# A change to a kernel

A Trainium2 kernel in raw Bass. Each change is traced through the code before it is run; then its result is given, and at the end why.

## The inputs

From the reference program:

~~~python
kernel_name = 'mk_sandwich_d4_jaxref_r8_18dee2'
~~~

The reference program's inputs, by name, type and shape:

~~~text
L0_attn_x: float32 [8, 256, 128]
L0_attn_qkv_w: float32 [128, 384]
L0_attn_qkv_b: float32 [384]
L0_attn_out_w: float32 [128, 128]
L0_attn_out_b: float32 [128]
L0_ffn_sg: float32 [352, 128]
L0_ffn_su: float32 [352, 128]
L0_ffn_sd: float32 [128, 352]
L0_ffn_rg: float32 [7, 352, 128]
L0_ffn_ru: float32 [7, 352, 128]
L0_ffn_rd: float32 [7, 128, 352]
L0_ffn_wr: float32 [7, 128]
L0_ffn_rb: float32 [7]
L1_attn_w_qkv: float32 [128, 384]
L1_attn_w_out: float32 [128, 128]
L1_attn_b_out: float32 [128]
L1_ffn_Wp1: float32 [128, 128]
L1_ffn_bp1: float32 [128]
L1_ffn_Wp2: float32 [128, 8]
L1_ffn_bp2: float32 [8]
L1_ffn_W1: float32 [8, 128, 256]
L1_ffn_b1: float32 [8, 256]
L1_ffn_W2: float32 [8, 256, 128]
L1_ffn_b2: float32 [8, 128]
L1_ffn_Wo: float32 [128, 128]
L1_ffn_bo: float32 [128]
L2_attn_Wq: float32 [128, 1024]
L2_attn_Wk: float32 [128, 256]
L2_attn_Wv: float32 [128, 256]
L2_attn_Wpost: float32 [1024, 128]
L2_ffn_Wp1: float32 [128, 128]
L2_ffn_bp1: float32 [128]
L2_ffn_Wp2: float32 [128, 8]
L2_ffn_bp2: float32 [8]
L2_ffn_W1: float32 [8, 128, 256]
L2_ffn_b1: float32 [8, 256]
L2_ffn_W2: float32 [8, 256, 128]
L2_ffn_b2: float32 [8, 128]
L2_ffn_Wo: float32 [128, 128]
L2_ffn_bo: float32 [128]
L3_attn_Wq: float32 [128, 128]
L3_attn_Wk: float32 [128, 128]
L3_attn_Wv: float32 [128, 128]
L3_attn_Wo: float32 [128, 128]
L3_ffn_centroid: float32 [8, 128]
L3_ffn_Wg: float32 [8, 128, 342]
L3_ffn_bg: float32 [8, 342]
L3_ffn_W1: float32 [8, 128, 342]
L3_ffn_b1: float32 [8, 342]
L3_ffn_W2: float32 [8, 342, 128]
L3_ffn_b2: float32 [8, 128]
~~~

## The kernel

This version passes the check below. Parts that the changes do not touch are left out, as marked.

~~~python
from contextlib import ExitStack
import math
import numpy as np
import concourse.bass as bass
from concourse import mybir
F32 = mybir.dt.float32
F32R = mybir.dt.float32r
U32 = mybir.dt.uint32
I32 = mybir.dt.int32
BF16 = mybir.dt.bfloat16
ALU = mybir.AluOpType
ACT = mybir.ActivationFunctionType
AX = mybir.AxisListType.X
P = 128
SEQS = 8
SEQ = 256
T = SEQ // P
TILES = SEQS * T
NH = 16
NG = 4
HG = NH // NG
# ... lines 22 to 25 left out
D64 = 64
# ... lines 27 to 36 left out
        self.sem, self.per = sem, per
# ... lines 38 to 46 left out
        self.sem, self.sig, self.per, self.n = sem, Signal(sem, per), per, 0
# ... lines 48 to 102 left out
        self.ps = ctx.enter_context(nc.psum_tensor(f"{name}_banks", [P, 8, BANK], F32))
    def sb(self, name, shape, dt=F32):
        return self.ctx.enter_context(self.nc.sbuf_tensor(f"{self.name}_{name}", shape, dt))
    def sem(self, name):
        self.sems.append(self.nc.alloc_semaphore(name=f"{self.name}_{name}"))
        return self.sems[-1]
# ... lines 109 to 116 left out
    def sb(self, name, shape, dt=F32):
        self.at = (self.at + 31) // 32 * 32
        tile = self.nc.alloc_sbuf_tensor_at(f"{self.prefix}_{name}", shape, dt, offset=self.at)
        self.at += 4 * math.prod(shape[1:])
        assert self.at <= self.end, (name, self.at, self.end)
        return tile
# ... lines 123 to 155 left out
        last = norm.apply(nc, j, f[:, j, :], f[:, j, :])
# ... lines 157 to 159 left out
        last = nc.vector.tensor_tensor(x[:, tile0 + j, :], x[:, tile0 + j, :], f[:, j, :], ALU.add)
# ... lines 161 to 163 left out
        self.sem, self.n = sem, 0
# ... lines 165 to 171 left out
        self.nc, self.st, self.g, self.n, self.a = nc, st, g, n, g.ahead
# ... lines 173 to 208 left out
    def __init__(self, nc, st, g, key, done, y, yT, hT, rT, f, t, banks, turn_banks=2, nav_banks=2,
                 together=((0, 1), (2, 3), (4,), (5,), (6,), (7,))):
        self.nav_banks, self.together = nav_banks, together
        self.nc, self.st, self.g, self.x, self.loaded, self.turn_banks = nc, st, g, g.x, g.loaded[key], turn_banks
# ... lines 213 to 363 left out
        before = i + 1 - self.turn_banks if i < SEQS - 1 else i
# ... lines 365 to 409 left out
def attention8(nc, g, layer, key, prefetch=None, background=None, spare=None, ffn_key=None, experts_dram=None,
# ... lines 411 to 413 left out
    S = 2 * HS
    SCALE = float(D8) ** -0.5
    DV = D8 + 1
    COLS = 32
# ... lines 418 to 420 left out
    with ExitStack() as ctx:
        st = Stage(nc, ctx, f"a{layer}")
        ps = st.ps
# ... lines 424 to 438 left out
        rowmax = [st.sb(f"rowmax{k}", [P, T, NH]) for k in range(2)]
        mrow = [st.sb(f"mrow{h}", [2 * NG, SEQ], F32R) for h in range(2)]
# ... lines 441 to 463 left out
        mrow_placed = [st.sem(f"mrow_placed{h}") for h in range(2)]
        steps = Count(st.sem("dve_steps"))
        Q_HI, Q_LO, K_HI, K_LO = (4 * k for k in range(4))
        valid = range(SEQS)
# ... lines 468 to 485 left out
        def bank_max(i, u):
            return 4 if i == 0 and u % 2 == 1 else 2
# ... lines 488 to 500 left out
        def _(sp):
            if prefetch:
                prefetch(sp)
            def place(i, h):
                sp.wait_ge(mrow_ready, 2 * i + h + 1)
                for jj in range(2):
                    r = 32 * (2 * pair(i, h) + jj) + ROWS
                    sp.dma_start(QT[i % 3][r:r + 1, :, :].bitcast(F32),
                                 mrow[h][NG * jj:NG * jj + NG, :].bitcast(F32)).then_inc(mrow_placed[h], 16)
# ... lines 510 to 618 left out
        def _(dve):
# ... lines 620 to 639 left out
            def maxima(i, u):
# ... lines 641 to 823 left out
        def _(act):
# ... lines 825 to 867 left out
            def row(i, h):
                act.wait_ge(max_ps, 2 * i + h + 1)
                if i >= 1:
                    act.wait_ge(mrow_placed[h], 32 * i)
                nc.scalar.activation(mrow[h][:, :], ps[0:2 * NG, h, 0:SEQ], ACT.Copy,
                                     scale=-1.0).then_inc(mrow_ready, 1)
            def step(s, u):
                ip, i1, i2, i3 = s - 1, s - 2, s - 3, s - 4
# ... lines 876 to 894 left out
                if u == MV and ip in valid and rope:
# ... lines 896 to 900 left out
                    nc.scalar.activation(V[ip % 4][:, :, :, 0:D8],
                                         ps[:, 0, 0:SEQ].rearrange("p (t h d) -> p t h d", t=T, h=NH),
                                         ACT.Copy).then_inc(v_ready, 1)
# ... lines 904 to 914 left out
                if u == MO and i3 in valid:
# ... lines 916 to 918 left out
                    nc.scalar.activation(cxT[:, :], ps[:, 7, 0:SEQ], ACT.Copy).then_inc(cxT_ready, 1)
# ... lines 920 to 955 left out
        def _(pe):
# ... lines 957 to 963 left out
            def scores(i1, i2, u):
# ... lines 965 to 967 left out
                if i2 in valid:
                    if k == 0:
                        pe.wait_ge(mrow_placed[h], 32 * (i2 + 1))
                    if S * i2 + u:
                        pe.wait_ge(exp_done, S * i2 + u)
                if i1 in valid:
                    if u == 0:
                        pe.wait_ge(stack_ready, 4 * (i1 + 1))
                    if i1 == 0 and u >= 2:
                        pe.wait_ge(rowmax_ready, u - 1)
                    if i1 >= 1:
                        pe.wait_ge(rowmax_ready, S * i1 + u)
# ... lines 980 to 983 left out
                for b in range(4):
                    if i2 in valid:
# ... lines 986 to 996 left out
                        if b == (3 if causal and k == 2 else 1):
                            last.then_inc(sT_ps, 1)
# ... lines 999 to 1016 left out
            def values(i, h, unit):
# ... lines 1018 to 1020 left out
                if kt == 0:
# ... lines 1022 to 1025 left out
                    pe.wait_ge(v_ready, i + 1)
# ... lines 1027 to 1069 left out
            def row_maxima(i, h):
                pe.wait_ge(rowmax_ready, S * i + (h + 1) * HS)
                j = 2 * pair(i, h)
                for t in range(T):
                    last = nc.tensor.transpose(ps[0:2 * NG, h, t * P:(t + 1) * P], rowmax[i % 2][:, t, HG * j:HG * j + 2 * HG],
                                               g.ident[:, :])
                last.then_inc(max_ps, 1)
            def step(s, u):
                ip, i1, i2, i3 = s - 1, s - 2, s - 3, s - 4
# ... lines 1079 to 1098 left out
                if u == 1 and ip in valid:
                    pe.wait_ge(yT_ready, ip + 1)
                    if i2 in valid:
                        pe.wait_ge(mrow_ready, 2 * i2 + 2)
# ... lines 1103 to 1114 left out
                if u == HS and i1 in valid:
                    pe.wait_ge(v_ready, min(ip + 1, SEQS))
# ... lines 1117 to 1121 left out
                if ip in valid:
                    if 0 in stacks(u) and s == (3 if causal else 2):
                        busy(4, 7)
                    for n in stacks(u):
# ... lines 1126 to 1132 left out
                        if n == 1:
                            pe.wait_ge(v_ready, ip + 1)
                            if i1 in valid:
                                pe.wait_ge(mrow_ready, 2 * i1 + 1)
# ... lines 1137 to 1162 left out
            def ffn_step(s, u):
                if s == LASTS + 3 and 1 <= u <= 6:
                    if u == 1:
                        pe.wait_ge(mrow_ready, 2 * SEQS)
# ... lines 1167 to 1175 left out
            for s in range(SLOTS):
                for u in range(S):
# ... lines 1178 to 1187 left out
                    elif n and s == SEQS + 1:
                        pe.wait_ge(mrow_ready, 2 * (s - 3) + 2)
# ... lines 1190 to 1247 left out
    def sb(name, shape, dt=F32R):
        return ctx.enter_context(nc.sbuf_tensor(f"e{layer}_{name}", shape, dt))
# ... lines 1250 to 1327 left out
def experts(nc, g, layer, key, w, mix=None, out=None):
# ... lines 1329 to 1340 left out
    with ExitStack() as ctx:
        st = Stage(nc, ctx, f"m{layer}")
        ps = st.ps
# ... lines 1344 to 1347 left out
        place = st.sb("place", [P, 2, TILES], I32)
# ... lines 1349 to 1365 left out
        before = st.sb("before", [P, NE, NE])
# ... lines 1367 to 1495 left out
        def _(pool):
# ... lines 1497 to 1530 left out
            for kind, r, *t in events:
# ... lines 1532 to 1554 left out
                if kind == "combine":
                    if not by_distance:
                        pool.wait_ge(parts_loaded[r], 32)
                        a = parts[r]
                        nc.gpsimd.tensor_tensor(a[:, 0, :, :], a[:, 0, :, :], a[:, 1, :, :], ALU.add).then_inc(sum_ready, 1)
# ... lines 1560 to 1563 left out
        def _(dve):
# ... lines 1565 to 1588 left out
            def moments(k, r, src, done):
# ... lines 1590 to 1598 left out
                nc.vector.tensor_scalar(var[k][:, tiles(r)], mv[k][:, tiles(r), 1], EPS, None, ALU.add).then_inc(done, 1)
# ... lines 1600 to 1650 left out
            def scores(r):
# ... lines 1652 to 1665 left out
                nc.vector.tensor_tensor(score[k][:, :, :], logits.rearrange("p (t e) -> p t e", t=RT),
                                        bc, ALU.add).then_inc(logits_read, 1)
# ... lines 1668 to 1707 left out
            def share(r):
# ... lines 1709 to 1719 left out
                else:
                    nc.vector.tensor_scalar(yrow[0][:, tiles(r), P + 1], th[k][:, :], -0.5, 0.5, ALU.mult, ALU.add)
                    nc.vector.tensor_scalar(yrow[1][:, tiles(r), P + 1], th[k][:, :], 0.5, 0.5, ALU.mult,
                                            ALU.add).then_inc(share_ready, 1)
            def spots(r):
# ... lines 1725 to 1732 left out
                nc.vector.tensor_tensor(spot[:, :, :], rank,
                                        region[:, :].rearrange("p (o e) -> p o e", o=1).to_broadcast([P, G, NE]),
                                        ALU.add).then_inc(rank_read, 1)
# ... lines 1736 to 1749 left out
            def block_table(k, first, ready):
# ... lines 1751 to 1755 left out
                expert, row = of_block[:, 0:1], of_block[:, 1:2]
# ... lines 1757 to 1761 left out
                nc.vector.tensor_scalar(block_map[k][:, 1:2], row, float(E * TILES), None, ALU.min).then_inc(ready, 1)
# ... lines 1763 to 1798 left out
            def results(i):
                kind, b = work[i]
                o = ps[:, out_bank(i), 0:2 * P]
                if kind == "shared":
                    dve.wait_ge(second_ready, i + 1)
                    nc.vector.tensor_tensor(shared[:, b, :], o[:, 0:P], shared[:, b, :], ALU.add).then_inc(result_ready, 1)
                    return
                dve.wait_ge(second_ready, i + 1)
                if by_distance:
                    if b >= RB:
                        dve.wait_ge(result_sent[b % RB], 16 * (b // RB))
                    nc.vector.scalar_tensor_tensor(result[b % RB][:, :], o[:, 0:P], yb[b % YB][:, P + 1:P + 2],
                                                   second[i % 2][:, :], ALU.mult, ALU.add).then_inc(result_ready, 1)
                else:
                    nc.vector.tensor_tensor(result[b % RB][:, :], o[:, 0:P], result[b % RB][:, :], ALU.add).then_inc(
                        result_ready, 1)
            def combine(r):
                a = parts[r]
                if by_distance:
                    dve.wait_ge(parts_loaded[r], 32)
                    nc.vector.tensor_tensor(a[:, 0, :, :], a[:, 0, :, :], a[:, 1, :, :], ALU.add).then_inc(f_ready, 1)
                else:
# ... lines 1821 to 1823 left out
                    nc.vector.tensor_tensor(a[:, 0, :, :], a[:, 0, :, :], shared[:, tiles(r), :], ALU.add).then_inc(f_ready, 1)
# ... lines 1825 to 1833 left out
            def added(r, ready, n, j0, j1):
                dve.wait_ge(ready, n)
                some = slice(r * RT + j0, r * RT + j1)
                nc.vector.tensor_tensor(x[:, some, :], x[:, some, :], parts[r][:, 1, j0:j1, :], ALU.add).then_inc(x_done, 1)
# ... lines 1838 to 1843 left out
            for n, (kind, r, *_) in enumerate(events):
# ... lines 1845 to 1869 left out
                if kind == "c_res":
                    dve.wait_ge(c_f_ready, r + 1)
                    nc.vector.tensor_tensor(x[:, tiles(r), :], x[:, tiles(r), :],
                                            cf[:, :].rearrange("p (t d) -> p t d", t=RT), ALU.add).then_inc(c_x_done, 1)
# ... lines 1874 to 1921 left out
        def _(act):
            def high(e):
# ... lines 1924 to 1930 left out
                nc.scalar.activation(down[0:r, 2, 0, :], raw_rest, ACT.Copy).then_inc(hi_ready, 1)
# ... lines 1932 to 1937 left out
            def high_y(i):
# ... lines 1939 to 1941 left out
                nc.scalar.activation(y_hi[i % 3][:, :], ps[:, 4, 0:P], ACT.Copy).then_inc(y_hi_ready, 1)
# ... lines 1943 to 1947 left out
            def high_hT(i):
# ... lines 1949 to 1951 left out
                nc.scalar.activation(hT_hi[i % 2][:, :, :], ps[:, 5, 0:FC * P].rearrange("p (c t) -> p c t", c=FC),
                                     ACT.Copy).then_inc(hT_hi_ready, 1)
            def results(i):
# ... lines 1955 to 1957 left out
                if kind == "shared":
                    nc.scalar.activation(shared[:, b, :], o, ACT.Copy).then_inc(second_ready, 1)
                elif by_distance:
                    if i >= 2:
                        act.wait_ge(result_ready, i - 1)
                    nc.scalar.activation(second[i % 2][:, :], o, ACT.Copy, scale=yb[b % YB][:, P + 1:P + 2]).then_inc(
                        second_ready, 1)
                else:
                    if b >= RB:
                        act.wait_ge(result_sent[b % RB], 16 * (b // RB))
                    nc.scalar.activation(result[b % RB][:, :], o, ACT.Copy).then_inc(second_ready, 1)
            for kind, r, *_ in events:
                if kind == "c_norm":
# ... lines 1971 to 1973 left out
                    nc.scalar.activation(cyT[:, :], ps[:, 0, :], ACT.Copy).then_inc(c_yT_ready, 1)
                if kind == "c_proj":
                    act.wait_ge(c_qk_ps, r + 1)
                    nc.scalar.activation(cqk[r % 2][:, :, :].rearrange("p (b t) c -> p b (t c)", b=2), ps[:, 2:4, :],
                                         ACT.Copy).then_inc(c_qk_ready, 1)
# ... lines 1979 to 1981 left out
                    nc.scalar.activation(cvT[r % 2][:, :], ps[:, 1, :], ACT.Copy).then_inc(c_v_ready, 1)
# ... lines 1983 to 1990 left out
                if kind == "c_zn":
# ... lines 1992 to 1994 left out
                    nc.scalar.activation(ccT[:, :], ps[:, 5, :], ACT.Copy).then_inc(c_cx_ready, 1)
# ... lines 1996 to 2000 left out
                if kind == "norm":
# ... lines 2002 to 2004 left out
                    nc.scalar.activation(yT[r % 2][:, :], ps[:, 7, :], ACT.Copy).then_inc(yT_ready, 1)
                    act.wait_ge(y_ready, r + 1)
                    n = P - 1 if by_distance else P
                    nc.scalar.activation(yrow[1][:, tiles(r), 0:n], yrow[0][:, tiles(r), 0:n], ACT.Copy).then_inc(copied, 1)
                if kind == "gap":
# ... lines 2010 to 2014 left out
                    else:
                        nc.scalar.activation(th[r % 2][:, :], gap[r % 2][:, :], ACT.Tanh, scale=0.5).then_inc(th_ready, 1)
# ... lines 2017 to 2037 left out
        def _(pe):
# ... lines 2039 to 2096 left out
            def ranks(r):
# ... lines 2098 to 2101 left out
                if not by_distance and r + 1 < RUNS:
                    pe.wait_ge(yT_ready, r + 2)
# ... lines 2104 to 2120 left out
            def turn(i):
# ... lines 2122 to 2130 left out
                nc.tensor.transpose(ps[:, 4, 0:P], src, g.ident[:, :]).then_inc(t_ps, 1)
# ... lines 2132 to 2142 left out
            def turn_h(i):
# ... lines 2144 to 2148 left out
                for c in range(FC):
                    r = rows_of[c]
                    last = nc.tensor.transpose(ps[0:r, 5, c * P:(c + 1) * P], h[i % 2][:, c * P:c * P + r], g.ident[:, :])
                last.then_inc(hT_ps, 1)
            def down(i, e):
# ... lines 2154 to 2159 left out
                both = o.rearrange("p (k d) -> p k d", k=2)
                _, _, part = weights(e)
                for c in range(FC):
                    r = down_rows_of[c]
                    mm(both, hT_hi[i % 2][0:r, c, :], part[0:r, c, :, :], start=c == 0, stop=False)
# ... lines 2165 to 2175 left out
            for kind, r, *_ in events:
                if kind == "c_norm":
# ... lines 2178 to 2181 left out
                    for j in range(RT):
                        last = nc.tensor.transpose(ps[:, 0, j * P:(j + 1) * P],
                                                   cy[:, j * P:(j + 1) * P] if r else g.ahead["y"][:, j, :], g.ident[:, :])
# ... lines 2185 to 2193 left out
                if kind == "norm":
                    if not by_distance:
                        keep_busy((0, 3, 7, 3)[r], next_gate)
                    if r >= 1:
                        pe.wait_ge(yT_ready, r)
# ... lines 2199 to 2205 left out
                    for j in range(RT):
                        last = nc.tensor.transpose(ps[:, 7, j * P:(j + 1) * P], yrow[0][:, r * RT + j, 0:P], g.ident[:, :])
                    last.then_inc(yT_ps, 1)
                if kind == "router":
                    if not by_distance:
                        keep_busy((2, 0, 3, 3)[r], next_gate)
                    pe.wait_ge(yT_ready, r + 1)
# ... lines 2213 to 2246 left out
            if not by_distance:
                pe.wait_ge(out_rstd, RUNS - 1)
                for _ in range(14):
                    mm(ps[:, 0, 0:P], g.ident[:, :], g.ident[:, :], start=True, stop=True)
GQA = [("wq", NH * D64), ("wk", NG * D64), ("wv", NG * D64), ("wpost", NH * D64)]
def head_of(pair, h):
    return HG * (2 * (pair // HG) + h) + pair % HG
def grouped_attention_ffn(nc, g, key, head_rows_dram, w, last_loads, ffn_key, experts_dram):
    SCALE = float(D64) ** -0.5
    COLS = 32
    PAIRS = NH // 2
    S = PAIRS
    x = g.x
    with ExitStack() as ctx:
        st = Stage(nc, ctx, "a2")
        ps = st.ps
# ... lines 2263 to 2267 left out
        over = Overlay(nc, "a2", w["offset"], w["bytes"])
        Q, K = {"hi": {}, "lo": {}}, {"hi": {}, "lo": {}}
        for k in (2, 0, 1):
            for part in ("hi", "lo"):
                Q[part][k] = over.sb(f"q_{part}{k}", [P, PAIRS, SEQ], F32R)
            for part in ("hi", "lo"):
# ... lines 2274 to 2289 stand in the diff
        recip_rows = nc.dram_tensor("recip_rows", [2, HG, NG, SEQ], F32).ap()
        craw = [st.sb(f"craw{k}", [P, PAIRS, SEQ]) for k in range(2)]
        stats = {k: st.sb(f"{k}_stats", [P, SEQS, T, 6]) for k in ("in", "out")}
# ... lines 2293 to 2296 left out
        (in_var, in_rstd, y_ready, yT_ps, yT_ready, q_ps, q_hi, q_lo, k_ps, k_hi, k_lo, v_ps, v_ready) = (
            st.sem(n) for n in ("in_var", "in_rstd", "y_ready", "yT_ps", "yT_ready", "q_ps", "q_hi", "q_lo", "k_ps", "k_hi",
                                "k_lo", "v_ps", "v_ready"))
        (score_ps, rowmax_ready, max_ps, mrow_ready, sT_ps, exp_done, pv_ps, craw_ready, sums_ps, recip_ready, recip_out, factor_ready,
         cx_ready, out_ps, f_ready, out_var, out_rstd, fn_ready, x_done) = (st.sem(n) for n in (
             "score_ps", "rowmax_ready", "max_ps", "mrow_ready", "sT_ps", "exp_done", "pv_ps", "craw_ready", "sums_ps",
# ... lines 2303 to 2309 stand in the diff
        LAST = SEQS - 1
        def bank_q(i, n):
            return {0: (6, 1, 6, 7), 1: (6, 1, 6, 1)}.get(i, (0, 1, 1, 0))[n]
# ... lines 2313 to 2319 left out
        def bank_max(i, u):
            return 4 if i == 0 and u % 2 == 1 else 2
# ... lines 2322 to 2333 left out
                   lambda i: ps[:, 4 + i % 2, 0:SEQ]))
        block = ctx.enter_context(nc.Block())
        def halves(bank):
# ... lines 2337 to 2351 stand in the diff
                    sp.dma_start(recip_rows[i % 2, k, :, :], recip[COLS * k:COLS * k + NG, :]).then_inc(recip_out, 16)
                sp.wait_ge(recip_out, 16 * HG * (i + 1))
                if i >= 1:
                    sp.wait_ge(cx_ready, NG * i)
                for k in range(HG):
                    n, h = k // 2, k % 2
                    sp.dma_start(factor[D64 * h:D64 * h + D64, :, n, :],
                                 recip_rows[i % 2, k:k + 1, :, :].to_broadcast([D64, NG, SEQ])).then_inc(factor_ready, 16)
# ... lines 2360 to 2371 stand in the diff
            ffn.load_experts(sp, 1, experts_dram)
            ffn.load_experts(sp, 2, experts_dram)
            last_loads(sp, "plane")
            last_loads(sp, "down")
        @block.gpsimd
        def _(pool):
# ... lines 2378 to 2381 left out
            def low_first_q(n):
                pool.wait_ge(q_hi, n + 1)
                pool.wait_ge(q_raw, n + 1)
                nc.gpsimd.tensor_tensor(Q["lo"][0][:, 2 * n:2 * n + 2, :], first_raw("q", n), Q["hi"][0][:, 2 * n:2 * n + 2, :].bitcast(F32),
                                        ALU.subtract).then_inc(q_lo, 1)
# ... lines 2387 to 2391 left out
            def prologue():
                pool.sem_inc(in_rstd, 1)
                nc.gpsimd.memset(maxima[:, :, :, :].bitcast(F32), 0.0).then_inc(maxima_clear, 1)
# ... lines 2395 to 2398 left out
                low_first_q(2)
                low_first_q(3)
                in_power(2)
# ... lines 2402 to 2411 stand in the diff
                    key_halves(s - 3, u)
                if u == 1 and i0 in valid:
                    in_power(i0)
# ... lines 2415 to 2418 left out
                if u == 4 and i4 in valid:
                    pool.wait_ge(fn_ready, i4 + 1)
                    nc.gpsimd.tensor_tensor(x[:, T * i4:T * i4 + T, :], x[:, T * i4:T * i4 + T, :], f[i4 % 2][:, :, :],
                                            ALU.add).then_inc(x_done, 1)
# ... lines 2423 to 2458 left out
        def _(dve):
            def moments(k, i, src, done):
# ... lines 2461 to 2469 left out
                nc.vector.tensor_scalar(var[k][:, i, :], mv[k][:, i, :, 1], EPS, None, ALU.add).then_inc(done, 1)
            def constant_columns():
                nc.vector.memset(sum_cols[:, :, :], 0.0)
                nc.vector.memset(ones_raw[:, :], 0.0).then_inc(constants, 1)
                dve.wait_ge(constants, 1)
                for j in range(NG):
                    nc.vector.memset(sum_cols[:, j, :].rearrange("p (c r) -> p c r", r=NG)[:, :, j:j + 1], 1.0)
                nc.vector.memset(ones_raw[0:1, :], 1.0)
                nc.vector.memset(ones_raw[D64:D64 + 1, :], 1.0).then_inc(constants, 1)
                dve.wait_ge(constants, 2)
                nc.vector.tensor_copy(ones_row[:, :], ones_raw[:, :]).then_inc(constants, 1)
            def low_q(i, n):
                dve.wait_ge(q_hi, NG * i + n + 1)
                if n == 0 and i >= 3:
                    dve.wait_ge(sT_ps, S * (i - 2))
                o = Q["hi"][i % 3][:, 2 * n:2 * n + 2, :].bitcast(F32)
                nc.vector.tensor_tensor(Q["lo"][i % 3][:, 2 * n:2 * n + 2, :], halves(bank_q(i, n)), o,
                                        ALU.subtract).then_inc(q_lo, 1)
# ... lines 2488 to 2491 left out
            def normalised(i, n):
                if n == 0:
                    dve.wait_ge(factor_ready, 16 * HG * (i + 1))
# ... lines 2495 to 2497 left out
            def normalised_last(n):
                if n == 0:
                    dve.wait_ge(craw_ready, PAIRS * LAST + PAIRS)
                dve.wait_ge(factor_ps, n + 1)
# ... lines 2502 to 2508 stand in the diff
            def finished(s, u):
                ip, i3, i4 = s - 1, s - 4, s - 5
# ... lines 2511 to 2518 left out
                if u == 1 and i4 in valid:
# ... lines 2520 to 2523 left out
                    nc.vector.tensor_tensor(f[i4 % 2][:, :, :], o, y[i4 % 6][:, :, :], ALU.add).then_inc(f_ready, 1)
# ... lines 2525 to 2534 left out
                if u == 6 and ip in valid and ip >= 2:
# ... lines 2536 to 2538 left out
                    nc.vector.tensor_copy(V[ip % 3][:, :, :, :],
                                          ps[:, 0, :].rearrange("p (t g d) -> p t g d", t=T, g=NG)).then_inc(v_ready, 1)
                if u == 6 and i3 in valid and i3 < LAST - 1:
                    normalised(i3, 0)
                if u == 7 and i3 in valid and i3 < LAST - 1:
                    normalised(i3, 1)
# ... lines 2545 to 2553 stand in the diff
            def in_normed(i):
                dve.wait_ge(in_rstd, i + 1)
# ... lines 2556 to 2561 left out
            def prologue():
# ... lines 2563 to 2569 left out
                dve.wait_ge(q_lo, NG)
# ... lines 2571 to 2595 left out
            def ffn_step(s, u):
# ... lines 2597 to 2601 left out
                if s == LAST + 3:
                    if u == 0:
                        dve.wait_ge(sT_ps, S * (LAST - 1))
# ... lines 2605 to 2656 left out
        def _(act):
            def high_q(i, n):
                act.wait_ge(q_ps, NG * i + n + 1)
                if n == 0 and i >= 3:
                    act.wait_ge(sT_ps, S * (i - 2))
                nc.scalar.activation(Q["hi"][i % 3][:, 2 * n:2 * n + 2, :], halves(bank_q(i, n)), ACT.Copy).then_inc(q_hi, 1)
# ... lines 2663 to 2675 stand in the diff
                    act.wait_ge(v_ps, i)
                nc.scalar.activation(yT[:, :], ps[:, 0, SEQ:2 * SEQ], ACT.Copy).then_inc(yT_ready, 1)
            def value_rows(i):
                act.wait_ge(v_ps, i + 1)
                nc.scalar.activation(V[i][:, :, :, :], ps[:, bank_v(i), :].rearrange("p (t g d) -> p t g d", t=T, g=NG),
                                     ACT.Copy).then_inc(v_ready, 1)
            def exps(i, u):
# ... lines 2683 to 2689 stand in the diff
            def raw_q(n):
                nc.scalar.activation(first_raw("q", n), halves(bank_q(0, n)),
                                     ACT.Copy).then_inc(q_raw, 1)
            def raw_k():
                nc.scalar.activation(first_raw("k", 0), halves(bank_k(0)),
                                     ACT.Copy).then_inc(k_raw, 1)
            def prologue():
# ... lines 2697 to 2699 left out
                raw_q(0)
                high_q(0, 1)
                raw_k()
                raw_q(1)
# ... lines 2704 to 2714 stand in the diff
                exps(0, 0)
# ... lines 2716 to 2732 stand in the diff
                        high_q(ip, 1)
                    if u == 3:
                        high_q(ip, 2)
# ... lines 2736 to 2738 left out
            def to_sbuf(i, u):
# ... lines 2740 to 2742 left out
                nc.scalar.activation(craw[i % 2][:, u, :], ps[:, 6, 0:SEQ], ACT.Copy).then_inc(craw_ready, 1)
            def step(s, u):
                i2 = s - 3
                finished(s, u)
                if i2 in valid and (i2, u) != (0, 0):
                    exps(i2, u)
                i, v = (i2, u - 1) if u else (i2 - 1, S - 1)
# ... lines 2750 to 2787 left out
        def _(pe):
            mm = nc.tensor.matmul
            pe.wait_ge(loaded, 16)
            def busy(n, bank):
                for _ in range(n):
                    mm(ps[:, bank, 0:P], g.ident[:, :], g.ident[:, :], start=True, stop=True)
            busy(2, 1)
            def maxima_scores(i, u):
                m, p = u // HG, i % 3
# ... lines 2797 to 2803 left out
                if i >= 2 and u == 0:
                    pe.wait_ge(k_lo, i + 1)
                    pe.wait_ge(q_lo, NG * i + NG)
                b = bank_max(i, u)
                if i == 0 and u >= 2:
                    pe.wait_ge(rowmax_ready, u - 1)
                if i >= 1:
                    pe.wait_ge(rowmax_ready, S * i + u)
                for t in range(T):
                    for h in range(2):
                        rows = slice(D64 * h, D64 * h + D64)
# ... lines 2815 to 2817 left out
            def scores(i, u):
                j, n, p = u // 2, u % 2, i % 3
                if i == 0 and u == 0:
                    pe.wait_ge(constants, 3)
                    pe.wait_ge(maxima_clear, 1)
                    pe.wait_ge(rowmax_ready, S)
# ... lines 2824 to 2831 stand in the diff
                    r = slice(D64 * h, D64 * h + D64)
                    mm(halves(4 + h), ones_row[r, :], maxima[r, j, n:n + 1, :].to_broadcast([D64, T, SEQ]),
                       start=True, stop=False)
                for kt in range(T):
                    keys = slice(kt * P, (kt + 1) * P)
                    for k_part, q_part in (("hi", "hi"), ("hi", "lo"), ("lo", "hi")):
                        for h in range(2):
                            rows = slice(D64 * h, D64 * h + D64)
                            last = mm(ps[:, 4 + h, kt * SEQ:(kt + 1) * SEQ], K[k_part][p][rows, u // HG, keys],
                                      Q[q_part][p][rows, u, :], start=False, stop=k_part == "lo" and kt == T - 1)
                last.then_inc(sT_ps, 1)
            def values(i, u):
                m, b = u // HG, u % 4
                pe.wait_ge(exp_done, S * i + u + 1)
                if u == 0:
                    pe.wait_ge(v_ready, i + 1)
                    if i == 0:
                        pe.wait_ge(q_lo, 2 * NG - 1)
                if PAIRS * i + u:
                    pe.wait_ge(craw_ready, PAIRS * i + u)
                for kt in range(T):
                    for h in range(2):
# ... lines 2854 to 2877 stand in the diff
                    o = 2 * n + h
                    last = mm(ps[:, bank_q(i, n), h * SEQ:(h + 1) * SEQ], at["wq"][:, o * P:(o + 1) * P], yT[:, :],
                              start=True, stop=True)
# ... lines 2881 to 2886 left out
            def turn(i):
                for t in range(T):
                    last = nc.tensor.transpose(ps[:, 0, SEQ + t * P:SEQ + (t + 1) * P], y[i % 6][:, t, :], g.ident[:, :])
# ... lines 2890 to 2895 left out
            def prologue():
# ... lines 2897 to 2899 left out
                pe.wait_ge(yT_ready, 1)
# ... lines 2901 to 2906 left out
                project_q(0, 2)
                maxima_scores(0, 2)
                pe.wait_ge(k_raw, 1)
# ... lines 2910 to 2925 stand in the diff
                pe.wait_ge(q_raw, 4)
                project_k(1)
                pe.wait_ge(v_ready, 1)
                project_q(1, 1)
# ... lines 2930 to 2941 stand in the diff
                pe.wait_ge(rowmax_ready, S * SEQS)
                pe.wait_ge(exp_done, S * SEQS)
                pe.wait_ge(ffn.yT_ready, LAST - 1)
# ... lines 2945 to 2957 left out
            def step(s, u):
                ip, i1, i2, i3, i4 = s - 1, s - 2, s - 3, s - 4, s - 5
                if i1 in valid:
                    maxima_scores(i1, u)
                if i2 in valid and (i2, u) != (0, 0):
                    scores(i2, u)
# ... lines 2964 to 2973 stand in the diff
                    factors_last()
                    post(LAST - 1, [1])
                if i2 == LAST and u in (3, 4, 7):
                    i = 2 * (3, 4, 7).index(u)
                    ffn.turned(pe, i)
# ... lines 2979 to 2992 stand in the diff
                    elif i4 in valid and i4 != LAST - 1:
                        post(i4)
# ... lines 2995 to 3001 stand in the diff
                    if ip >= 1:
                        pe.wait_ge(k_lo, ip)
# ... lines 3004 to 3019 stand in the diff
                    project_q(ip, 2)
# ... lines 3021 to 3028 stand in the diff
                    if ip in valid:
# ... lines 3030 to 3036 stand in the diff
                for u in range(S):
                    step(s, u)
# ... lines 3039 to 3078 left out
def program(nc, a, out_dram):
    g = Globals()
    with ExitStack() as ctx:
        def sb(name, shape, dt=F32):
            return ctx.enter_context(nc.sbuf_tensor(name, shape, dt))
        g.x = sb("x", [P, TILES, P])
        g.ident = sb("ident", [P, P])
# ... lines 3086 to 3129 left out
        def load_rest(sp):
            sp.dma_start(g.ident[:, :], a["ident"]).then_inc(g.loaded["first"], 16)
# ... lines 3132 to 3146 left out
        over = Overlay(nc, "late", over_early, early_bytes)
        g.w |= {k: over.sb(f"w_{k}", a[k].shape) for k in late}
# ... lines 3149 to 3152 left out
        sb("late_weights", [P, (over.at - over_early) // 4])
# ... lines 3154 to 3158 left out
def packed(inputs):
# ... lines 3160 to 3162 left out
    a = {"x": f32("L0_attn_x"), "ident": np.eye(P, dtype=np.float32)}
# ... lines 3164 to 3176 left out
    for pair in range(NH // 2):
        for h in range(2):
            head_rows[32 * (2 * (pair % 2) + h) + pair // 2, pair, D64 * h:D64 * h + D64] = 1.0
    a["head_rows"] = head_rows
    pick = np.zeros((HG, 32, HG, D8 + 1), np.float32)
    for h in range(HG):
# ... lines 3183 to 3240 left out
~~~

## The check

Each version is built for the chip and then run in the instruction-level simulator with its race detector on. The run must end, and the outputs must be finite and agree with the reference within bounds. A version can fail by a data race, a semaphore race, a deadlock, NaN or inf, wrong values, a read of memory that it has not written, or a refusal by the build. The simulator fills memory that was never written with NaN and refuses most reads of bytes that still belong to an earlier tile. The race detector takes semaphore waits and drains, with what follows from them, as order. Queue order serves between TensorE's matmuls and transposes, except in the row-tile case below; on another engine it does not order a compute instruction's write after an earlier compute instruction's read, whatever the distance. It also counts as data races, when nothing orders them, two engines on one PSUM bank and 32-partition quadrant, reads included; two matmuls from different row tiles of one tiling mode into one bank and quadrant; and two Pool instructions in which different Q7 cores both read or both write the same 16 partitions, the cores being counted from each operand's start partition. A wait on an engine's compute instruction covers its earlier compute instructions. Most reads of SBUF or PSUM bytes last written under another tensor's name are refused, padding included.

## Change 1, to the kernel above

~~~diff
--- before.py
+++ after.py
@@ -2274,16 +2274,16 @@
                 K[part][k] = over.sb(f"k_{part}{k}", [P, NG // 2, SEQ], F32R)
         V = [st.sb(f"V{k}", [P, T, NG, D64]) for k in range(3)]
         sum_cols = st.sb("sum_cols", [P, NG, COLS])
-        rowmax = [st.sb(f"rowmax{k}", [P, T, NG, 2, 2]) for k in range(2)]
-        mrow = [st.sb(f"mrow{k}", [HG, SEQ], F32R) for k in range(2)]
+        rowmax = [st.sb(f"rowmax{k}", [P, T, 2, 2, HG]) for k in range(2)]
+        mrow = [st.sb(f"mrow{k}", [2 * HG, SEQ], F32R) for k in range(2)]
         maxima = over.sb("maxima", [P, NG, 2, SEQ], F32R)
+        both = [over.sb(f"both{k}", [P, 2, SEQ]) for k in range(S)]
         over = Overlay(nc, "a2", w["offset"], w["gu_hi_bytes"])
         y_f, yT_f = over.sb("y_f", [P, SEQS, T, P]), over.sb("yT_f", [P, SEQS, SEQ])
         hT_f = over.sb("hT_f", [P, 2, 2, SEQ])
         ones_raw = st.sb("ones_raw", [P, P])
         ones_row = st.sb("ones_row", [P, P], F32R)
         probs = [st.sb(f"probs{k}", [P, 2, T, SEQ]) for k in range(4)]
-        both = [st.sb(f"both{k}", [P, 2, SEQ]) for k in range(4)]
         recip = st.sb("recip", [P, SEQ])
         factor = st.sb("factor", [P, NG, 2, SEQ])
         head_rows = st.sb("head_rows", [P, PAIRS, P])
@@ -2303,7 +2303,7 @@
              "recip_ready", "recip_out", "factor_ready", "cx_ready", "out_ps", "f_ready", "out_var", "out_rstd", "fn_ready", "x_done"))
         q_raw, k_raw = st.sem("q_raw"), st.sem("k_raw")
         both_ready, head_rows_loaded, factor_ps = (st.sem(n) for n in ("both_ready", "head_rows_loaded", "factor_ps"))
-        mrow_placed = [st.sem(f"mrow_placed{k}") for k in range(NG)]
+        mrow_placed = [st.sem(f"mrow_placed{k}") for k in range(2)]
         steps = Count(st.sem("dve_steps"))
         valid = range(SEQS)
         SLOTS = SEQS + 5
@@ -2337,15 +2337,15 @@
             return ps[:, bank, :].rearrange("p (h t) -> p h t", h=2)
         @block.sync
         def _(sp):
-            def place(i, j):
-                sp.wait_ge(mrow_ready, NG * i + j + 1)
+            def place(i, b):
+                sp.wait_ge(mrow_ready, 2 * i + b + 1)
                 if i >= 1:
-                    sp.wait_ge(sT_ps, S * (i - 1) + 2 * j + 2)
+                    sp.wait_ge(sT_ps, S * (i - 1) + HG * (b + 1))
                 else:
                     sp.wait_ge(maxima_clear, 1)
                 for h in range(2):
-                    sp.dma_start(maxima[D64 * h:D64 * h + 1, j, :, :].bitcast(F32),
-                                 mrow[j % 2][2 * h:2 * h + 2, :].bitcast(F32)).then_inc(mrow_placed[j], 16)
+                    sp.dma_start(maxima[D64 * h:D64 * h + 1, 2 * b:2 * b + 2, :, :].bitcast(F32),
+                                 mrow[b][HG * h:HG * h + HG, :].bitcast(F32)).then_inc(mrow_placed[b], 16)
             def spread(i):
                 sp.wait_ge(recip_ready, i + 1)
                 for k in range(HG):
@@ -2360,12 +2360,11 @@
             sp.dma_start(head_rows[:, :, :], head_rows_dram).then_inc(head_rows_loaded, 16)
             for s in range(2, SLOTS):
                 if s - 3 in valid:
-                    place(s - 3, NG - 1)
+                    place(s - 3, 1)
                 if s - 4 in valid and s - 4 != LAST:
                     spread(s - 4)
                 if s - 2 in valid:
-                    for j in range(NG - 1):
-                        place(s - 2, j)
+                    place(s - 2, 0)
             sp.wait_ge(sT_ps, S * SEQS)
             ffn.load_experts(sp, 0, experts_dram)
             last_loads(sp, "gu")
@@ -2402,10 +2401,10 @@
             def key_halves(i, u):
                 n = S * i + u
                 pool.wait_ge(exp_done, n + 1)
-                if n >= 4:
-                    pool.wait_ge(sums_ps, (n - 4) // 2 + 1)
+                if i >= 1:
+                    pool.wait_ge(sums_ps, 2 * (i - 1) + u // HG + 1)
                 p = probs[u % 4]
-                nc.gpsimd.tensor_tensor(both[u % 4][:, :, :], p[:, :, 0, :], p[:, :, 1, :], ALU.add).then_inc(both_ready, 1)
+                nc.gpsimd.tensor_tensor(both[u][:, :, :], p[:, :, 0, :], p[:, :, 1, :], ALU.add).then_inc(both_ready, 1)
             def step(s, u):
                 i0, i4 = s, s - 5
                 if s - 3 in valid:
@@ -2502,7 +2501,7 @@
                 c = craw[LAST % 2][:, 2 * n:2 * n + 2, :]
                 nc.vector.tensor_tensor(c, c, halves(2 + n), ALU.mult).then_inc(cx_ready, 1)
             def reciprocals(i):
-                dve.wait_ge(sums_ps, NG * i + NG)
+                dve.wait_ge(sums_ps, 2 * i + 2)
                 if i >= 1:
                     dve.wait_ge(recip_out, 16 * HG * i)
                 nc.vector.reciprocal(recip[:, :], ps[:, 7, 0:SEQ]).then_inc(recip_ready, 1)
@@ -2545,9 +2544,9 @@
             def row_max(i, u):
                 dve.wait_ge(score_ps, S * i + u + 1)
                 if u == 0 and i >= 2:
-                    dve.wait_ge(max_ps, NG * (i - 1))
-                j, n, b = u // 2, u % 2, bank_max(i, u)
-                nc.vector.reduce_max(rowmax[i % 2][:, :, j, :, n].rearrange("p t h -> p h t"),
+                    dve.wait_ge(max_ps, 2 * (i - 1))
+                b = bank_max(i, u)
+                nc.vector.reduce_max(rowmax[i % 2][:, :, u // HG, :, u % HG].rearrange("p t h -> p h t"),
                                      ps[:, b:b + 2, :].rearrange("p h (t k) -> p h t k", t=T), AX).then_inc(rowmax_ready, 1)
             def in_moments(i):
                 moments("in", i, lambda j: x[:, i * T + j, :], in_var)
@@ -2663,13 +2662,11 @@
             def high_k(i):
                 act.wait_ge(k_ps, i + 1)
                 nc.scalar.activation(K["hi"][i % 3][:, :, :], halves(bank_k(i)), ACT.Copy).then_inc(k_hi, 1)
-            def row(i, j):
-                act.wait_ge(max_ps, NG * i + j + 1)
-                if j >= 2:
-                    act.wait_ge(mrow_placed[j - 2], 32 * (i + 1))
-                elif i >= 1:
-                    act.wait_ge(mrow_placed[j + 2], 32 * i)
-                nc.scalar.activation(mrow[j % 2][:, :], ps[0:HG, 0, 0:SEQ], ACT.Copy, scale=-1.0).then_inc(mrow_ready, 1)
+            def row(i, b):
+                act.wait_ge(max_ps, 2 * i + b + 1)
+                if i >= 1:
+                    act.wait_ge(mrow_placed[b], 32 * i)
+                nc.scalar.activation(mrow[b][:, :], ps[0:2 * HG, 0, 0:SEQ], ACT.Copy, scale=-1.0).then_inc(mrow_ready, 1)
             def turned(i):
                 act.wait_ge(yT_ps, i + 1)
                 if i >= 1:
@@ -2683,7 +2680,7 @@
                 act.wait_ge(sT_ps, S * i + u + 1)
                 if u >= 4 or i >= 1:
                     n = S * i + u - 4
-                    act.wait_ge(sums_ps, n // 2 + 1)
+                    act.wait_ge(both_ready, n + 1)
                     act.wait_ge(pv_ps, n + 1)
                 nc.scalar.activation(probs[u % 4][:, :, :, :].rearrange("p h t q -> p h (t q)"), ps[:, 4:6, :], ACT.Exp,
                                      scale=SCALE).then_inc(exp_done, 1)
@@ -2704,11 +2701,10 @@
                 high_q(0, 2)
                 high_q(0, 3)
                 raw_q(2)
+                raw_q(3)
                 row(0, 0)
-                raw_q(3)
                 value_rows(0)
                 turned(1)
-                row(0, 1)
                 high_q(1, 0)
                 high_k(1)
                 high_q(1, 1)
@@ -2716,17 +2712,16 @@
                 high_q(1, 2)
                 value_rows(1)
                 high_q(1, 3)
-                row(0, 2)
             def finished(s, u):
                 ip, i1, i2 = s - 1, s - 2, s - 3
                 if u == 1 and ip in valid:
                     if i2 in valid:
-                        act.wait_ge(max_ps, NG * i2 + 4)
+                        act.wait_ge(max_ps, 2 * i2 + 2)
                     turned(ip)
                 if u == 1 and i2 in valid:
-                    row(i2, 3)
-                if u in (3, 5, 7) and i1 in valid:
-                    row(i1, (u - 3) // 2)
+                    row(i2, 1)
+                if u == 5 and i1 in valid:
+                    row(i1, 0)
                 if ip in valid:
                     if u == 2:
                         high_q(ip, 0)
@@ -2824,8 +2819,8 @@
                 if i < 2 and u == 0:
                     pe.wait_ge(k_lo, i + 1)
                     pe.wait_ge(q_lo, NG * i + NG)
-                if n == 0:
-                    pe.wait_ge(mrow_placed[j], 32 * (i + 1))
+                if u % HG == 0:
+                    pe.wait_ge(mrow_placed[u // HG], 32 * (i + 1))
                 if S * i + u:
                     pe.wait_ge(exp_done, S * i + u)
                 for h in range(2):
@@ -2854,24 +2849,25 @@
                         last = mm(ps[h * D64:(h + 1) * D64, 6, 0:SEQ], V[i % 3][:, kt, 2 * m + h, :], probs[b][:, h, kt, :],
                                   start=kt == 0, stop=kt == T - 1)
                 last.then_inc(pv_ps, 1)
-            def sums(i, j):
-                if j == 0:
+            def sums(i, b):
+                if b == 0:
                     if i >= 1:
                         pe.wait_ge(recip_ready, i)
                     else:
                         pe.wait_ge(k_lo, 2)
-                pe.wait_ge(both_ready, S * i + 2 * j + 2)
-                for h in range(2):
-                    for n in range(2):
-                        k = 2 * n + h
-                        last = mm(ps[k * COLS:(k + 1) * COLS, 7, 0:SEQ], sum_cols[:, j, :], both[(2 * j + n) % 4][:, h, :],
-                                  start=j == 0, stop=j == NG - 1)
+                pe.wait_ge(both_ready, S * i + HG * (b + 1))
+                for j in (2 * b, 2 * b + 1):
+                    for h in range(2):
+                        for n in range(2):
+                            k = 2 * n + h
+                            last = mm(ps[k * COLS:(k + 1) * COLS, 7, 0:SEQ], sum_cols[:, j, :], both[2 * j + n][:, h, :],
+                                      start=j == 0, stop=j == NG - 1)
                 last.then_inc(sums_ps, 1)
-            def row_maxima(i, j):
-                pe.wait_ge(rowmax_ready, S * i + 2 * j + 2)
+            def row_maxima(i, b):
+                pe.wait_ge(rowmax_ready, S * i + HG * (b + 1))
                 for t in range(T):
-                    last = nc.tensor.transpose(ps[0:HG, 0, t * P:(t + 1) * P],
-                                               rowmax[i % 2][:, t, j, :, :].rearrange("p h n -> p (h n)"), g.ident[:, :])
+                    last = nc.tensor.transpose(ps[0:2 * HG, 0, t * P:(t + 1) * P],
+                                               rowmax[i % 2][:, t, b, :, :].rearrange("p h n -> p (h n)"), g.ident[:, :])
                 last.then_inc(max_ps, 1)
             def project_q(i, n):
                 for h in range(2):
@@ -2910,16 +2906,14 @@
                 project_q(0, 3)
                 maxima_scores(0, 3)
                 maxima_scores(0, 4)
-                row_maxima(0, 0)
                 pe.wait_ge(q_raw, 2)
                 project_v(0)
                 maxima_scores(0, 5)
+                row_maxima(0, 0)
                 pe.wait_ge(y_ready, 2)
                 pe.wait_ge(mrow_ready, 1)
                 turn(1)
                 maxima_scores(0, 6)
-                pe.wait_ge(yT_ready, 2)
-                row_maxima(0, 1)
                 pe.wait_ge(q_raw, 3)
                 project_q(1, 0)
                 maxima_scores(0, 7)
@@ -2930,12 +2924,11 @@
                 scores(0, 0)
                 pe.wait_ge(q_lo, 5)
                 project_q(1, 2)
-                pe.wait_ge(mrow_ready, 2)
+                pe.wait_ge(yT_ready, 2)
                 project_v(1)
                 pe.wait_ge(q_lo, 6)
                 project_q(1, 3)
                 pe.wait_ge(v_ready, 2)
-                row_maxima(0, 2)
             def factors_last():
                 pe.wait_ge(head_rows_loaded, 16)
                 pe.wait_ge(recip_ready, LAST + 1)
@@ -2964,10 +2957,10 @@
                 i, v = (i2, u - 1) if u else (i3, S - 1)
                 if i in valid:
                     values(i, v)
-                    if v % 2 == 1:
-                        sums(i, v // 2)
+                    if v % HG == HG - 1:
+                        sums(i, v // HG)
                 if i3 == LAST and u == 0:
-                    pe.wait_ge(mrow_ready, NG * SEQS)
+                    pe.wait_ge(mrow_ready, 2 * SEQS)
                     ffn.navigation(pe, 0)
                     post(LAST - 1, [0])
                     ffn.logit(pe, 0)
@@ -2979,14 +2972,14 @@
                     ffn.turned(pe, i + 1)
                 if u == 0:
                     if i2 in valid:
-                        pe.wait_ge(mrow_ready, NG * i2 + 3)
+                        pe.wait_ge(mrow_ready, 2 * i2 + 1)
                     if ip in valid:
                         pe.wait_ge(y_ready, ip + 1)
                         if ip >= 1:
                             pe.wait_ge(v_ready, ip)
                         turn(ip)
                     if i2 in valid:
-                        row_maxima(i2, 3)
+                        row_maxima(i2, 1)
                     if i4 == LAST:
                         pe.wait_ge(ffn.chosen_ready, 1)
                         post(LAST)
@@ -2995,7 +2988,7 @@
                 if u == 1 and ip in valid:
                     pe.wait_ge(yT_ready, ip + 1)
                     if i2 in valid:
-                        pe.wait_ge(mrow_ready, NG * i2 + 4)
+                        pe.wait_ge(mrow_ready, 2 * i2 + 2)
                     if ip == 2:
                         pe.wait_ge(q_lo, 2 * NG)
                     project_q(ip, 0)
@@ -3004,16 +2997,12 @@
                     if i4 in valid:
                         pe.wait_ge(f_ready, i4 + 1)
                     project_q(ip, 1)
-                if u in (2, 4, 6) and i1 in valid:
-                    if NG * i1 + u // 2 - 1:
-                        pe.wait_ge(mrow_ready, NG * i1 + u // 2 - 1)
-                    if u == 2 and ip in valid:
-                        pe.wait_ge(q_lo, NG * ip + 1)
-                    if u == 4 and ip in valid:
+                if u == 4 and i1 in valid:
+                    if i1:
+                        pe.wait_ge(mrow_ready, 2 * i1)
+                    if ip in valid:
                         pe.wait_ge(q_lo, NG * ip + 4)
-                    if u == 6 and ip in valid:
-                        pe.wait_ge(v_ready, ip + 1)
-                    row_maxima(i1, u // 2 - 1)
+                    row_maxima(i1, 0)
                 if u == 2 and ip in valid:
                     if ip >= 1:
                         pe.wait_ge(q_lo, NG * ip + 2)
@@ -3021,8 +3010,6 @@
                 if u == 3 and ip in valid:
                     if ip >= 1:
                         pe.wait_ge(q_lo, NG * ip + 3)
-                    if i1 in valid:
-                        pe.wait_ge(mrow_ready, NG * i1 + 1)
                     project_q(ip, 3)
                     project_k(ip)
                 if u == 5:
@@ -3030,7 +3017,7 @@
                         if ip >= 1:
                             pe.wait_ge(q_lo, NG * ip + 4)
                         if i1 in valid:
-                            pe.wait_ge(mrow_ready, NG * i1 + 2)
+                            pe.wait_ge(mrow_ready, 2 * i1 + 1)
                         project_v(ip)
             prologue()
             for s in range(3, SLOTS):
~~~

### Trace

1. Hunks, in the diff's order.
- Buffers: `rowmax` becomes [P, T, 2, 2, HG], `mrow` becomes eight rows, and `both` goes from four tiles to eight, from the stage into the overlay after `maxima`.
- Semaphores: `mrow_placed` shrinks from four to two.
- SP: `place(i, b)` moves four heads per row; the slot loop calls it twice.
- Pool: `key_halves` indexes `both[u]` and waits on `sums_ps` from i = 1.
- DVE: `reciprocals` and `row_max` counts and indices change.
- ACT: `row(i, b)` reads ps[0:8, 0, 0:256]; `exps` waits on `both_ready` instead of `sums_ps`; the prologue drops two `row` calls and moves `raw_q(3)` up; `finished` calls `row` twice.
- PE: `scores` waits, `sums`, `row_maxima`, prologue order, and per-slot waits change.

2. Row layout. DVE writes `rowmax[i % 2][:, :, u // HG, :, u % HG]`. For u = 6 this is b = 1, column 2. The transpose takes "(h n)", so output partition is 4h + n. `place` copies rows 4h..4h+3 into `maxima[64h, 2b:2b+2, :, :]`, 4·256 elements on each side. Row n = 2 of b = 1 lands at j = 3, n = 0, and `scores` for u = 6 reads `maxima[r, 3, 0]`. The values agree.

3. Are `rowmax` and `mrow` reused too soon? At i = 2, u = 0, `row_max` waits `max_ps` 2·(2−1) = 2, which covers both transposes of sequence 0. `row(i, b)` waits `mrow_placed[b]` 32·i, two DMAs of 16 for each earlier sequence. At i = 7 that is 224. No later `place` on that semaphore can start before the matching `mrow_ready`, so the full count belongs to the earlier copies. Both reuses are covered.

4. `maxima` reuse: `place(i, b)` waits `sT_ps` 8(i−1) + 4(b+1), the end of the four `scores` that read those two j. `scores(i, 0)` and `scores(i, 4)` wait 32(i+1) on the two semaphores. Could this be circular? In slot s, PE issues `row_maxima(i2, 1)` at u = 0, ACT does `row(i2, 1)` at u = 1, SP then places it, and `scores(i2, 4)` follows at u = 4. The order runs forward.

5. `both` and `probs`. `key_halves(1, 0)` waits `sums_ps` 1, after `sums(0, 0)` read `both[0..3]`; `key_halves(1, 4)` waits 2. `sums(i, 1)` waits `both_ready` 8i + 8. `exps(0, 4)` has n = 0 and waits `both_ready` 1 and `pv_ps` 1, so the Pool and PE reads of `probs[0]` are finished. `reciprocals(7)` waits `sums_ps` 16, two per sequence over eight. Counts agree.

6. Overlay room. Q is 6·8 KiB, K is 6·2 KiB, `maxima` 8 KiB and `both` 8·2 KiB: 48 + 12 + 8 + 16 = 84 KiB, from 68. `w["bytes"]` is not printed, so whether the assertion holds cannot be formed. Also, SP starts its final loads after `sT_ps` 64, while `both` of the last sequence is read later by `sums(7, 1)`. Which bytes `last_loads` fills, and what it waits for, are left out. This stays open and carries no verdict.

7. ACT prologue. Printed order: `raw_q(2)`, `raw_q(3)`, `row(0, 0)`, `value_rows(0)`, `turned(1)`, `high_q(1, 0)`. `turned(1)` waits `yT_ps` 2 and, as i ≥ 1, `v_ps` 1; then it runs `nc.scalar.activation(yT[:, :], ps[:, 0, SEQ:2 * SEQ], ...)` and increments `yT_ready` to 2. So one single `yT` buffer is overwritten for sequence 1.

8. PE prologue. The order is now `row_maxima(0, 0)`; wait `y_ready` 2; wait `mrow_ready` 1; `turn(1)`; `maxima_scores(0, 6)`; wait `q_raw` 3; `project_q(1, 0)`; `maxima_scores(0, 7)`. The removed pair was `pe.wait_ge(yT_ready, 2)` and `row_maxima(0, 1)`. The first of these returns only later, in place of `mrow_ready` 2, ahead of `project_v(1)`.

9. Does `project_q(1, 0)` need that wait? Its matmul is `mm(ps[:, bank_q(i, n), ...], at["wq"][...], yT[:, :], ...)`, and its body opens straight on `for h in range(2)`, with no wait in it. It must read the `yT` of sequence 1, which `turned(1)` writes.

10. Does some other printed wait imply `yT_ready` 2? `q_raw` 3 is `raw_q(2)`, two instructions ahead of `row(0, 0)` on ACT, so it says nothing about `turned(1)`. `mrow_ready` 1 is `row(0, 0)`, also earlier than `turned(1)`. For `maxima_scores(0, 6)` the printed wait is `rowmax_ready` 5, a DVE count from scores of sequence 0. The stretch from `project_q(0, 3)` to `maxima_scores(0, 7)` is printed whole. `q_raw` 4 and `v_ready` 1, taken before the next projections, also precede `turned(1)` on ACT. The first printed link that follows it is `q_lo` 5, which needs `high_q(1, 0)`, and that comes after `project_q(1, 0)`.

11. Consequence. Once `turn(1)` completes, ACT is free to write `yT`, while PE, a separate engine, goes on to read the same bytes. The Trainium skill's architecture page has the engines running in parallel and synchronising only through semaphores, so nothing orders this ACT write against this PE read, in either direction. `project_q(1, 0)` may take sequence 0's rows, or a mixture. `project_k(1)` and `project_q(1, 1)` have only the waits of step 10 printed before them and are exposed too.

12. Steady slots for contrast: at u = 1 `pe.wait_ge(yT_ready, ip + 1)` stands before `project_q(ip, 0)`, so ip = 2 to 7 remain ordered. The gap is confined to the prologue for sequence 1.

13. Bank 0 in the prologue: `turn(1)` follows `mrow_ready` 1, so ACT's read in `row(0, 0)` is finished. `row_maxima(0, 1)` now falls at slot 3, u = 0, behind `turn(2)`; that u = 0 block waits `mrow_ready` 1, and the prologue already waited `yT_ready` 2 before `project_v(1)`. No second conflict appears there.

14. Ranking. The overlay question rests on unprinted sizes and loads. The unordered `yT` access holds on every schedule, in this stage's prologue, and the race detector needs only the missing order. Wrong projections for sequence 1 would be a later effect. The forecast is a data race on `yT` between `turned(1)` and `project_q(1, 0)`.

Verdict before the run: it fails with a data race (chance of passing: 4 in 100).

### Result

The version failed with a data race.

~~~text
RaceCondition: Single-core race (core 0)
WRITE(a2_yT) without proper synchronization with prior op READ(a2_yT) which is PE instruction #3533, but this WRITE is only synchronized with PE instructions through #3527.
Prior Instruction I-13963 :  PE Matmult out=[dt.float32@a2_banks_set+3328:[[4096, 128], [1, 256]]] in=[dt.float32@a2_yT_set:[[256, 128], [1, 256]], dt.float32@late_w_att2_8476_set+128:[[2560, 128], [1, 128]]] start_tensor_calc=True stop_tensor_calc=True tile_size=(128, 128) tile_position=(0, 0)  update:S[a2_q_ps]++1
Current Instruction I-13277 : ACT Activation wait:S[a2_v_ps]>=1 out=[dt.float32@a2_yT_set:[[256, 128], [1, 256]]] in=[dt.float32@a2_banks_set+256:[[4096, 128], [1, 256]], 0, 1, 0] func=ActivationFunctionType.Copy  update:S[a2_yT_ready]++1
~~~

## Trying a fix

Step 9, with steps 10 and 11, found this. The current write of `a2_yT` is the activation in `turned(1)`, ordered with PE only through #3527. The prior read, PE #3533, is `project_q(1, 0)` with h = 1: bank 6, offset 3328, `wq` column 128. PE must wait for `yT_ready` 2 before that projection.

~~~diff
--- before.py
+++ after.py
@@ -2915,4 +2915,5 @@
                 turn(1)
                 maxima_scores(0, 6)
+                pe.wait_ge(yT_ready, 2)
                 pe.wait_ge(q_raw, 3)
                 project_q(1, 0)
~~~

The wait puts the `yT` write before `project_q(1, 0)`, `project_k(1)` and `project_q(1, 1)`. It should not deadlock: `turned(1)` needs `turn(1)`, `project_v(0)` and ACT work whose printed PE producers all stand earlier. The later wait for 2 stays harmless. The remaining risk is the enlarged overlay: `both` may not fit, or the final loads may overwrite it before `sums(7, 1)` reads it. That rests on left-out lines and is the main doubt. Chance of passing: 85 in 100.

The patched version passed the check.

The run confirms that the added `yT_ready` 2 wait cures the fault, with no deadlock and no further report; the patched version was not run on a chip. The later wait for 2 before `project_v(1)` is now redundant. No part of the change is given up. The wait could equally stand directly before `project_q(1, 0)`. The pass also settles, for the check, the overlay doubt, which rested on left-out lines.

## Why change 1 failed

A read on one engine that must see what another engine writes needs, somewhere before it, a wait that is met only by that write or by something ordered after it. In the passing kernel `pe.wait_ge(yT_ready, 2)` ahead of `row_maxima(0, 1)` gave this to the projections as well.

The hazard is there on a chip as well: by the Trainium skill's architecture overview, engines are ordered only by semaphores, so the projection can read sequence 0's `yT` or a mixture (not run).

The trace in hindsight. Steps 7 to 10 decided it, and they hold. The message confirms the pair that step 14 named. Step 11's further readers, `project_k(1)` and `project_q(1, 1)`, follow from the code, but the message stops at the first pair.

Step 6 left the overlay size and the final loads open, on left-out lines. The build and the run of the patched version settle both for the check, since the patch leaves them untouched: the space suffices, and the late reads of `both` raise no report. The run also gave no report against the counts in steps 2 to 5 or the bank 0 order in step 13.

To carry over. When a change removes an instruction together with the wait beside it, list every later reader that relied on that wait, and check that some remaining wait before it is met only by the write or by something that follows it; here a wait moved down to `project_v(1)` left three earlier projections of `yT` uncovered.
